# A change to a kernel

A Trainium2 kernel in raw Bass. Each change is traced through the code before it is run; then its result is given, and at the end why.

## The inputs

From the reference program:

~~~python
kernel_name = 'mk_dlrm_tower_d1_rec_r8_b34b01'
~~~

The reference program's inputs, by name, type and shape:

~~~text
r_dense_t: float32 [2048, 256]
ids: int32 [2048, 26]
tbl_0: float32 [1000, 64]
tbl_1: float32 [1000, 64]
tbl_2: float32 [1000, 64]
tbl_3: float32 [125000, 64]
tbl_4: float32 [12500, 64]
tbl_5: float32 [12500, 64]
tbl_6: float32 [12500, 64]
tbl_7: float32 [1000, 64]
tbl_8: float32 [12500, 64]
tbl_9: float32 [12500, 64]
tbl_10: float32 [1000, 64]
tbl_11: float32 [125000, 64]
tbl_12: float32 [125000, 64]
tbl_13: float32 [12500, 64]
tbl_14: float32 [12500, 64]
tbl_15: float32 [1000, 64]
tbl_16: float32 [1250, 64]
tbl_17: float32 [12500, 64]
tbl_18: float32 [1000, 64]
tbl_19: float32 [1000, 64]
tbl_20: float32 [1250, 64]
tbl_21: float32 [1000, 64]
tbl_22: float32 [1000, 64]
tbl_23: float32 [1250, 64]
tbl_24: float32 [1000, 64]
tbl_25: float32 [1250, 64]
W_top1: float32 [768, 512]
b_top1: float32 [512]
W_top2: float32 [512, 256]
b_top2: float32 [256]
W_top3: float32 [256, 1]
L0_rec_Wd: float32 [128, 256]
L0_rec_gd: float32 [128]
L0_rec_bd: float32 [128]
L0_rec_Ws: float32 [128, 64]
L0_rec_gs: float32 [128]
L0_rec_bs: float32 [128]
L0_rec_Wsi: float32 [32, 26]
L0_rec_gsi: float32 [32]
L0_rec_bsi: float32 [32]
L0_rec_Wl: float32 [512, 528]
L0_rec_gl: float32 [512]
L0_rec_bl: float32 [512]
~~~

## The kernel

This version passes the check below. Parts that the changes do not touch are left out, as marked.

~~~python
from contextlib import ExitStack
import numpy as np
import concourse.bass as bass
from concourse import mybir
F32 = mybir.dt.float32
F32R = mybir.dt.float32r
I32 = mybir.dt.int32
ALU = mybir.AluOpType
ACT = mybir.ActivationFunctionType
AX = mybir.AxisListType.X
EPS = 1e-5
VOCAB = [1000, 1000, 1000, 125000, 12500, 12500, 12500, 1000, 12500, 12500, 1000, 125000, 125000,
# ... lines 13 to 15 left out
D = 64
E = 128
NP = 32
DD = 256
ML = 512
USED = 384
H1, H2 = 512, 256
SQ = 4
GU = 8
SU = SQ * GU
UB = 4
SB = UB * SU
GB = UB * GU
NB = B // SB
NT = 13
PAIRS = (4, 3, 3, 3)
FIRST = (0, 4, 7, 10)
# ... lines 33 to 35 left out
SPAN = 6
UH = SU // 2
SLOTS = NP + 2
KC = 5
NK = 18
ZROW = NP * SLOTS
PACK = 384
# ... lines 43 to 50 left out
    at = [pair_at(p, k + 1) for k in range(NK) for p in range(NP)]
    taken, rows = set(), []
    for pair in at:
        if pair is None or pair in taken:
# ... lines 55 to 63 left out
def samples_of(t):
    return 128 * t // NF, (128 * t + 127) // NF
def parts_of_u(j):
    lo, hi = UH * j, UH * j + UH - 1
    parts = []
    for t in range(NT):
        first, last = samples_of(t)
        if first <= hi and last >= lo:
            parts.append((t, max(first, lo), min(last, hi)))
    assert parts[-1][0] < FIRST[j] + PAIRS[j]
    return parts
def dlrm_kernel(nc, a):
    scratch = nc.dram_tensor("products", (NB, UB, GU, 128, SLOTS), F32, kind="Internal").ap()
    with ExitStack() as ctx:
        def sb(name, shape, dt=F32):
            return ctx.enter_context(nc.sbuf_tensor(name, shape, dt))
        def pb(name):
            return ctx.enter_context(nc.psum_tensor(name, [128, 512], F32))
        def sem(name):
            return ctx.enter_context(nc.semaphore(name))
        eye = sb("eye", [128, 128])
# ... lines 85 to 93 left out
        bias_w = sb("bias_w", [128, E], F32R)
        bias_c = sb("bias_c", [128, SQ, SQ * NP], F32R)
# ... lines 96 to 99 left out
        wy_high = sb("wy_high", [128, E], F32R)
        wy_low = sb("wy_low", [128, E], F32R)
        gram = sb("gram", [128, 128])
# ... lines 103 to 106 left out
        wsi_c = sb("wsi_c", [128, NT * SPAN, NP])
# ... lines 108 to 115 left out
        b1z = sb("b1z", [128, 4])
        w2 = sb("w2", [128, 4, H2])
        b2 = sb("b2", [128, 2])
        w3 = sb("w3", [128, 2])
# ... lines 120 to 129 left out
        rows = sb("rows", [128, UB, GU, D])
        et = sb("et", [128, GU // 2, 128])
        prod = sb("prod", [128, GU, D])
        var_e = sb("var_e", [128, GU])
        var_g = sb("var_g", [128, GU])
        sd_e = sb("sd_e", [128, GU])
        rs_e = sb("rs_e", [128, GU])
        rows_n = sb("rows_n", [128, NT, 2, D])
        ut_high = sb("ut_high", [128, UH * NP], F32R)
        ut_low = sb("ut_low", [128, UH * NP], F32R)
        y_sq = sb("y_sq", [E, SU, NP])
        y_sum = sb("y_sum", [E, SU])
        y_sd = sb("y_sd", [E, SU])
        y_rs = sb("y_rs", [E, SU])
        feat = sb("feat", [E, UB, SU, SLOTS])
        zs = sb("zs", [128, 2, GU, SLOTS])
# ... lines 146 to 154 left out
        x_full = sb("x_full", [128, E])
        zb = sb("zb", [128, ZPAD])
        zc = sb("zc", [128, KC * 128])
        zt_high = sb("zt_high", [128, KC, 128], F32R)
        zt_low = sb("zt_low", [128, KC, 128], F32R)
        l_stat = sb("l_stat", [128, 6])
        l_mv = sb("l_mv", [128, 2])
        l_sd = sb("l_sd", [128, 1])
        l_rs = sb("l_rs", [128, 1])
        z_hat = sb("z_hat", [128, USED])
        hz = sb("hz", [128, 3, 128])
        h1 = sb("h1", [128, 4, 128])
        h2 = sb("h2", [128, 2, 128])
        y_row = sb("y_row", [1, NB, SB])
        eps_col = sb("eps_col", [128, 1])
        p_t, p_q, p_u, p_z, p_a, p_b = (pb(n) for n in ("p_t", "p_q", "p_u", "p_z", "p_a", "p_b"))
        p_y = ctx.enter_context(nc.psum_tensor("p_y", [128, 1024], F32))
        skew = zb[:, 3:3 + NP * (SLOTS + 1)].rearrange("b (p k) -> b p k", k=SLOTS + 1)
        plain = zb[:, 0:ZROW].rearrange("b (p c) -> b p c", c=SLOTS)
        diagonals = skew.rearrange("b p k -> b k p")
        slot_first = plain.rearrange("b p c -> b c p")
# ... lines 176 to 204 left out
        gathered = [sem(f"gathered{j}") for j in range(UB)]
        index_ready = sem("index_ready")
        et_put = sem("et_put")
        et_ready = sem("et_ready")
        q_done = sem("q_done")
        q_used = sem("q_used")
        var_summed = sem("var_summed")
        var_ready = sem("var_ready")
        sd_ready = sem("sd_ready")
        rs_ready = sem("rs_ready")
        rows_ready = sem("rows_ready")
        u_done = sem("u_done")
        ut_high_ready = sem("ut_high_ready")
        ut_low_ready = sem("ut_low_ready")
        y_done = sem("y_done")
        sq_ready = sem("sq_ready")
        y_summed = sem("y_summed")
        y_sd_ready = sem("y_sd_ready")
        y_rs_ready = sem("y_rs_ready")
        y_ready = sem("y_ready")
        z_done = sem("z_done")
        zs_ready = sem("zs_ready")
        z_stored = [sem(f"z_stored{m}") for m in range(2)]
        dense_x_in = sem("dense_x_in")
        dt_put = sem("dt_put")
        dt_ready = sem("dt_ready")
# ... lines 231 to 236 left out
        xt_ready = sem("xt_ready")
        zb_in = [sem(f"zb_in{quarter}") for quarter in range(UB)]
        read_begun = sem("read_begun")
        sum_put = sem("sum_put")
        zc_ready = sem("zc_ready")
        zt_done = sem("zt_done")
        zt_ready = sem("zt_ready")
        zt_low_ready = sem("zt_low_ready")
        pack_done = sem("pack_done")
        pack_ready = sem("pack_ready")
        l_done = sem("l_done")
        l_stat_ready = sem("l_stat_ready")
        l_var_ready = sem("l_var_ready")
        l_sd_ready = sem("l_sd_ready")
        l_rs_ready = sem("l_rs_ready")
        z_hat_ready = sem("z_hat_ready")
        hz_done = sem("hz_done")
        hz_ready = sem("hz_ready")
        h1_done = sem("h1_done")
        h1_half_done = sem("h1_half_done")
        h1_ready = sem("h1_ready")
        h2_done = sem("h2_done")
        h2_ready = sem("h2_ready")
# ... lines 260 to 279 stand in the diff
        FOLD = ((0, 1, 2), (3, 4))
        assert [c for chunks in FOLD for c in chunks] == list(range(KC))
        N_FIRST, N_X, N_TOP = 5, 3, 5
        block = ctx.enter_context(nc.Block())
        @block.sync
        def _(sp):
# ... lines 286 to 293 left out
            sp.dma_start(span_mask[:], a["span_mask"]).then_inc(wsi_in, 16)
            sp.dma_start(ids[:, 2:], a["ids"][:, 2:]).then_inc(ids_in, 16)
            dense = a["dense"].rearrange("(n b) d -> n b d", b=SB)
            def load_dense(i):
                sp.dma_start(dense_x[:], dense[i]).then_inc(dense_x_in, 16)
            def read_quarter(of, quarter):
# ... lines 300 to 308 stand in the diff
                        sp.wait_ge(dt_put, i + 1)
                        load_dense(i + 1)
                    if present(n, j)[2]:
                        of, quarter = (i - 1 if j < 2 else i), (j - 2) % UB
                        sp.wait_ge(zs_ready, UB * i + j - 1)
                        sp.dma_start(scratch[of, quarter].rearrange("g r c -> r g c"),
                                     zs[:, j % 2]).then_inc(z_stored[j % 2], 16)
                        if j < 2:
                            sp.wait_ge(z_stored[j % 2], 32 * i)
                            read_quarter(of, quarter)
                        if j == 3:
                            if layer:
                                sp.wait_ge(zc_ready, 2 * i)
                                sp.sem_inc(read_begun, 1)
                            for m in range(2):
                                sp.wait_ge(z_stored[m], 32 * i + 16)
                                read_quarter(of, m)
# ... lines 326 to 334 left out
            sp.wait_ge(et_put, 2)
            sp.dma_start(wl[:], a["Wl_rows"].rearrange("(c p) m -> p c m", p=128)).then_inc(wl_in, 16)
            def load_top():
                sp.dma_start(b1[:], a["b1"]).then_inc(top_weights_in, 16)
                sp.dma_start(w1[:, 3:5, :], a["W1"][ML:ML + DD, :].rearrange("(c p) m -> p c m", p=128)
                             ).then_inc(top_weights_in, 16)
# ... lines 341 to 347 stand in the diff
            sp.wait_ge(out_stored, 16)
        @block.gpsimd
        def _(pool):
            for n in range(NB):
                for j in range(UB):
                    k = UB * n + j
# ... lines 354 to 365 left out
        def _(pe):
            def hidden_1(n, m, chunks, out, start=True, stop=True):
                for c in chunks:
                    last = nc.tensor.matmul(out, w1[:, c, 128 * m:128 * m + 128],
                                            hz[:, c, :] if c < 3 else dt_all[:, n - 2, c - 3, :],
                                            start=start and c == chunks[0], stop=stop and c == chunks[-1])
                return last
            def turn_z_hat(i):
                pe.wait_ge(z_hat_ready, i - 1)
                for c in range(3):
                    last = nc.tensor.transpose(p_b[:, 128 * c:128 * c + 128], z_hat[:, 128 * c:128 * c + 128], eye[:])
                last.then_inc(hz_done, 1)
            def layer_matmuls(i, n):
                pe.wait_ge(zt_ready, i)
                pe.wait_ge(zt_low_ready, 2 * i - 1)
                if n == 1:
                    pe.wait_ge(top_ready, 1)
                for c in range(KC):
                    nc.tensor.matmul(p_b[:], zt_high[:, c, :], wk_low[:, c, :], start=c == 0, stop=False)
                for c in range(KC):
                    nc.tensor.matmul(p_b[:], zt_high[:, c, :], wk_high[:, c, :], start=False, stop=False)
                pe.wait_ge(zt_low_ready, 2 * i)
                for c in range(KC):
                    last = nc.tensor.matmul(p_b[:], zt_low[:, c, :], wk_high[:, c, :], start=False, stop=c == KC - 1)
                last.then_inc(l_done, 1)
# ... lines 391 to 394 left out
            nc.tensor.transpose(p_t[:, 0:E], wc_gs[:].rearrange("e h d -> e (h d)"), eye[:])
            nc.tensor.matmul(p_q[0:D, 0:D], wc[:], wc[:], start=True, stop=True)
            nc.tensor.matmul(p_q[D:2 * D, 0:D], wc[:], wc[:], start=True, stop=True).then_inc(wy_done, 1)
            pe.wait_ge(bs_picked, 1)
            nc.tensor.matmul(p_b[:, E:2 * E], bs_pick[:], eye[:], start=True, stop=True)
            pe.wait_ge(wsi_ready, 1)
# ... lines 401 to 409 stand in the diff
                        pe.wait_ge(gathered[j], 32 * PAIRS[j] * (i + 1))
                        after(pe, et_ready, k)
                        for m in range(PAIRS[j]):
                            last = nc.tensor.transpose(
                                p_t[:, 128 * m:128 * m + 128],
                                rows[:, j, 2 * m:2 * m + 2, :].rearrange("r g d -> r (g d)"), eye[:])
# ... lines 416 to 423 left out
                    if lag1:
# ... lines 425 to 428 left out
                        of = (j - 1) % UB
                        parts = parts_of_u(of)
# ... lines 431 to 437 left out
                        last.then_inc(u_done, 1)
                    if now:
                        pe.wait_ge(et_ready, k + 1)
                        after(pe, q_used, k)
                        for m in range(PAIRS[j]):
# ... lines 443 to 454 stand in the diff
                                                    start=c == 0, stop=c == 1)
                        last.then_inc(out_done, 1)
                    if lag1:
                        after(pe, y_ready, k - 1)
# ... lines 459 to 472 left out
                    if j == 3 and layer:
                        if n == 1:
                            pe.wait_ge(wk_summed, 1)
                        pe.wait_ge(zc_ready, 2 * i)
                        if units:
                            pe.wait_ge(xt_ready, i + 1)
# ... lines 479 to 486 stand in the diff
                        pe.wait_ge(x_weights_in, 16 * N_X)
                        for c in range(2):
                            last = nc.tensor.matmul(p_a[:, 0:E], dt[:, c, :], wd[:, c, :], start=c == 0, stop=c == 1)
                        last.then_inc(x_done, 1)
                    if lag2:
                        pe.wait_ge(y_ready, k - 1)
# ... lines 493 to 507 left out
                    if n == 0 and j >= 2:
                        if j == 2:
                            pe.wait_ge(bl_ready, 1)
                            pe.wait_ge(wl_in, 16)
                            pe.wait_ge(fold_ready, 1)
                        for c in FOLD[j - 2]:
# ... lines 514 to 529 stand in the diff
                                last = nc.tensor.matmul(p_b[:, 128 * m:128 * m + 128],
# ... lines 531 to 586 stand in the diff
                nc.scalar.activation(h1[:, m, :], of, ACT.Relu, bias=b1z[:, m:m + 1]).then_inc(h1_ready, 1)
            def relu_2(m, of):
                nc.scalar.activation(h2[:, m, :], of[:, 128 * m:128 * m + 128], ACT.Relu, bias=b2[:, m:m + 1]).then_inc(h2_ready, 1)
            def put_out(i, of):
                nc.scalar.copy(y_row[:, i - 2, :], of[0:1, 256:384]).then_inc(out_ready, 1)
# ... lines 592 to 600 stand in the diff
                        act.wait_ge(et_put, k + 1)
# ... lines 602 to 613 stand in the diff
                        act.wait_ge(u_done, k)
                        after(act, y_done, k - 1)
                        nc.scalar.copy(ut_high[:], p_u[:]).then_inc(ut_high_ready, 1)
                    if j == 3 and layer:
                        for quarter in range(UB):
                            act.wait_ge(zb_in[quarter], 16 * i)
                        act.wait_ge(sum_put, i)
                        after(act, pack_done, i - 1)
                        nc.scalar.copy(zc[:, 0:NK * NP].rearrange("b (k p) -> b k p", p=NP), diagonals[:, 0:NK, :]
# ... lines 623 to 639 stand in the diff
                        act.wait_ge(xt_done, i + 1)
# ... lines 641 to 652 stand in the diff
                        act.wait_ge(var_ready, k + 1)
                        m = 2 * PAIRS[j]
                        nc.scalar.activation(sd_e[:, 0:m], var_g[:, 0:m], ACT.Sqrt).then_inc(sd_ready, 1)
                    if j == 3 and layer:
                        act.wait_ge(zt_done, i)
# ... lines 658 to 670 left out
                    if j == 0 and units:
                        act.wait_ge(x_var_ready, i + 1)
                        nc.scalar.activation(x_sd[:], x_mv[:, 1:2], ACT.Sqrt, bias=eps_col[:]).then_inc(x_sd_ready, 1)
                    if n == 1 and j == 3:
                        act.wait_ge(top_ready, 1)
                    if (n, j) in ((0, 3), (1, 1)):
                        if n == 1:
                            act.wait_ge(wk_summed, 1)
# ... lines 679 to 711 stand in the diff
            nc.vector.tensor_tensor(index[:, 0, 0:PAIRS[0], :], ids[:, 1, 0:PAIRS[0], :], row_base[:, 0:PAIRS[0], :], ALU.add
                                    ).then_inc(index_ready, 1)
            nc.vector.tensor_tensor(index[:, 0, PAIRS[0]:, :], ids[:, 1, PAIRS[0]:, :], row_base[:, PAIRS[0]:, :], ALU.add
                                    ).then_inc(index_ready, 1)
            nc.vector.memset(eps_col[:], EPS).then_inc(prepared, 1)
            nc.vector.memset(gram[:], 0.0).then_inc(prepared, 1)
# ... lines 718 to 813 left out
            def normalize_layer(i):
                dve.wait_ge(l_done, i - 1)
                nc.vector.bn_stats(l_stat[:], p_b[:]).then_inc(l_stat_ready, 1)
                dve.wait_ge(top_weights_in, 16 * N_TOP)
                dve.wait_ge(l_stat_ready, i - 1)
                nc.vector.bn_aggr(l_mv[:], l_stat[:]).then_inc(l_var_ready, 1)
                dve.wait_ge(l_sd_ready, i - 1)
                nc.vector.reciprocal(l_rs[:], l_sd[:]).then_inc(l_rs_ready, 1)
# ... lines 822 to 833 stand in the diff
                        nc.vector.tensor_tensor(ut_low[:], p_u[:], ut_high[:].bitcast(F32), ALU.subtract).then_inc(ut_low_ready, 1)
                    if now:
                        dve.wait_ge(q_done, k + 1)
                        m = 2 * PAIRS[j]
                        nc.vector.tensor_tensor(prod[:, 0:m].rearrange("r g d -> r (g d)"), p_q[:, 0:D * m],
                                                rows[:, j, 0:m, :].rearrange("r g d -> r (g d)"), ALU.mult).then_inc(q_used, 1)
# ... lines 840 to 887 left out
                    if j == 3 and units:
                        after(dve, zc_ready, 2 * i)
                        nc.vector.tensor_reduce(skew[:, NP - 1:NP, 16], x_full[:], AX, ALU.add).then_inc(sum_put, 1)
                    if n == 0 and j == 1:
                        prepare_fold()
                    if n == 0 and 1 <= j < 3 or n == 1 and j == 0:
# ... lines 894 to 900 stand in the diff
    from concourse.bass_utils import run_bass_kernel_spmd as _run
    x = {k: np.asarray(v) for k, v in inputs.items()}
    pairs = interaction_rows()
    wl_cols = np.concatenate([x["L0_rec_Wl"].T, np.zeros((1, ML), np.float32)])
    first = np.array([r[1] for r in pairs]).reshape(KC, 128).T
# ... lines 906 to 908 left out
    at = np.arange(NT * 128)
# ... lines 910 to 964 left out
~~~

## The check

Each version is built for the chip and then run in the instruction-level simulator with its race detector on. The run must end, and the outputs must be finite and agree with the reference within bounds. A version can fail by a data race, a semaphore race, a deadlock, NaN or inf, wrong values, a read of memory that it has not written, or a refusal by the build. The simulator fills memory that was never written with NaN and refuses most reads of bytes that still belong to an earlier tile.

## Change 1, to the kernel above

~~~diff
--- before.py
+++ after.py
@@ -260,20 +260,23 @@
         out_done = sem("out_done")
         out_ready = sem("out_ready")
         out_stored = sem("out_stored")
+        LAST_H1 = (p_y[:, 0:128], p_y[:, 128:256], p_y[:, 512:640], p_t[:, 0:128])
+        LAST_H2 = (p_q[:, 0:128], p_z[:, 0:128])
+        zc_shared = sem("zc_shared")
+        h1_shared = sem("h1_shared")
+        h2_shared = sem("h2_shared")
         def after(eng, semaphore, count):
             if not isinstance(count, int) or count > 0:
                 eng.wait_ge(semaphore, count)
         def stages(n):
             return n < NB, 1 <= n <= NB, 2 <= n
-        def iterations(eng, body, peel=False):
-            body(0, 0)
-            body(1, 1)
-            with eng.Fori(2, NB - 1 if peel else NB) as i:
-                body(i, 2)
-            if peel:
-                body(NB - 1, NB - 1)
-            body(NB, NB)
-            body(NB + 1, NB + 1)
+        def iterations(eng, body, ending):
+            body(0, 0, range(UB))
+            body(1, 1, range(UB))
+            with eng.Fori(2, NB - 1) as i:
+                body(i, 2, range(UB))
+            body(NB - 1, NB - 1, range(UB - 1))
+            ending()
         def present(n, j):
             units, layer, _ = stages(n)
             return units, (layer if j < 1 else units), (layer if j < 2 else units)
@@ -300,9 +303,9 @@
                 sp.sem_inc(read_begun, 1)
                 sp.dma_start(zb[SU * quarter:SU * quarter + SU, 0:ZROW],
                              scratch[of, quarter].rearrange("g (s p) c -> (g s) (p c)", s=SQ)).then_inc(zb_in[quarter], 16)
-            def body(i, n):
+            def body(i, n, js):
                 units, layer, top = stages(n)
-                for j in range(UB):
+                for j in js:
                     if n == 0 and j == 3:
                         load_top()
                     if j == 2 and n < NB - 1:
@@ -341,7 +344,24 @@
                 sp.dma_start(w2[:], a["W2"].rearrange("(c p) m -> p c m", p=128)).then_inc(top_weights_in, 16)
                 sp.dma_start(b2[:], a["b2"]).then_inc(top_weights_in, 16)
                 sp.dma_start(w3[:], a["W3"]).then_inc(top_weights_in, 16)
-            iterations(sp, body, peel=True)
+            def store(of, quarter):
+                sp.wait_ge(zs_ready, UB * of + quarter + 1)
+                sp.dma_start(scratch[of, quarter].rearrange("g r c -> r g c"),
+                             zs[:, quarter % 2]).then_inc(z_stored[quarter % 2], 16)
+            def ending():
+                of = NB - 1
+                store(of, 1)
+                sp.wait_ge(zc_ready, 2 * of)
+                sp.sem_inc(read_begun, 1)
+                for m in range(2):
+                    sp.wait_ge(z_stored[m], 32 * of + 16)
+                    read_quarter(of, m)
+                store(of, 2)
+                store(of, 3)
+                for m in range(2):
+                    sp.wait_ge(z_stored[m], 32 * of + 32)
+                    read_quarter(of, 2 + m)
+            iterations(sp, body, ending)
             sp.wait_ge(out_ready, NB)
             sp.dma_start(a["out"].rearrange("(a b) c -> a (b c)", a=1),
                          y_row[:].rearrange("p n b -> p (n b)")).then_inc(out_stored, 16)
@@ -401,9 +421,9 @@
             nc.tensor.matmul(p_u[:, 0:SQ * NP], row_pick[:], wsi_c[:, 0:SQ, :].rearrange("r s p -> r (s p)"),
                              start=True, stop=True).then_inc(c_picked, 1)
             pe.wait_ge(units_ready, 1)
-            def body(i, n):
+            def body(i, n, js):
                 units, layer, top = stages(n)
-                for j in range(UB):
+                for j in js:
                     k = UB * i + j
                     now, lag1, lag2 = present(n, j)
                     if now:
@@ -443,12 +463,12 @@
                             last = nc.tensor.matmul(p_q[:, 128 * m:128 * m + 128], et[:, m, :], gram[:],
                                                     start=True, stop=True)
                         last.then_inc(q_done, 1)
-                    if j == 0 and top and n < NB:
+                    if j == 0 and top:
                         turn_z_hat(i)
                     if j == 2 and units:
                         pe.wait_ge(x_ready, i + 1)
                         nc.tensor.transpose(p_a[:, 128:256], x_full[:], eye[:]).then_inc(xt_done, 1)
-                    if j == 3 and top and n < NB:
+                    if j == 3 and top:
                         pe.wait_ge(h2_ready, 2 * (i - 1))
                         for c in range(2):
                             last = nc.tensor.matmul(p_b[0:1, 256:384], w3[:, c:c + 1], h2[:, c, :],
@@ -479,8 +499,7 @@
                         for c in range(KC - 1):
                             last = nc.tensor.transpose(p_a[:, 128 * c:128 * c + 128], zc[:, 128 * c:128 * c + 128], eye[:])
                         last.then_inc(zt_done, 1)
-                        if n < NB:
-                            after(pe, out_ready, i - 1)
+                        after(pe, out_ready, i - 1)
                         nc.tensor.transpose(p_b[:, PACK:PACK + 128], zc[:, 512:640], eye[:]).then_inc(pack_done, 1)
                     if j == 0 and units:
                         pe.wait_ge(dt_ready, 2 * (i + 1))
@@ -514,16 +533,16 @@
                             last = nc.tensor.matmul(p_b[:], fold[:, c, :], wl[:, c, :], start=c == 0, stop=c == KC - 1)
                         if j == 3:
                             last.then_inc(fold_done, 1)
-                    if j == 0 and top and n < NB:
+                    if j == 0 and top:
                         pe.wait_ge(dt_ready, 2 * (i - 1))
                         pe.wait_ge(hz_ready, i - 1)
                         for m in range(2):
                             hidden_1(i, m, (0, 1, 2, 3, 4), p_b[:, 128 * m:128 * m + 128])
-                    if j == 1 and top and n < NB:
+                    if j == 1 and top:
                         for m in range(2, 4):
                             last = hidden_1(i, m, (0, 1, 2, 3, 4), p_b[:, 128 * m:128 * m + 128])
                         last.then_inc(h1_done, 1)
-                    if j == 2 and top and n < NB:
+                    if j == 2 and top:
                         pe.wait_ge(h1_ready, 4 * (i - 1))
                         for m in range(2):
                             for c in range(4):
@@ -531,56 +550,150 @@
                                                         w2[:, c, 128 * m:128 * m + 128], h1[:, c, :],
                                                         start=c == 0, stop=c == 3)
                         last.then_inc(h2_done, 1)
-                    if j == 0 and n == NB:
-                        layer_matmuls(NB - 1, NB - 1)
-                    if j == 1 and n == NB:
-                        turn_z_hat(NB)
-                        pe.wait_ge(dt_ready, 2 * NB)
-                        pe.wait_ge(hz_ready, NB - 1)
-                        for m in range(4):
-                            last = hidden_1(NB, m, (0, 1, 2, 3, 4), p_y[:, 128 * m:128 * m + 128])
-                        last.then_inc(h1_done, 1)
-                    if j == 2 and n == NB:
-                        pe.wait_ge(h1_ready, 4 * (NB - 1))
-                        for m in range(2):
-                            for c in range(4):
-                                last = nc.tensor.matmul(p_y[:, 512 + 128 * m:640 + 128 * m],
-                                                        w2[:, c, 128 * m:128 * m + 128], h1[:, c, :],
-                                                        start=c == 0, stop=c == 3)
-                        last.then_inc(h2_done, 1)
-                    if j == 3 and n == NB:
-                        pe.wait_ge(h2_ready, 2 * (NB - 1))
-                        for c in range(2):
-                            last = nc.tensor.matmul(p_u[0:1, 256:384], w3[:, c:c + 1], h2[:, c, :], start=c == 0, stop=c == 1)
-                        last.then_inc(out_done, 1)
-                    if j == 3 and layer and n != NB - 1:
+                    if j == 3 and layer:
                         layer_matmuls(i, n)
-                    if j == 0 and n == NB + 1:
-                        for m in range(4):
-                            hidden_1(NB + 1, m, (3, 4), p_y[:, 512 * (m // 2) + 128 * (m % 2):512 * (m // 2) + 128 * (m % 2) + 128],
-                                     start=m % 2 == 0, stop=False)
-                        turn_z_hat(NB + 1)
-                        pe.wait_ge(hz_ready, NB)
-                        for m in range(4):
-                            last = hidden_1(NB + 1, m, (0, 1, 2),
-                                            p_y[:, 512 * (m // 2) + 128 * (m % 2):512 * (m // 2) + 128 * (m % 2) + 128],
-                                            start=False, stop=m % 2 == 1)
-                            if m % 2 == 1:
-                                last.then_inc(h1_half_done, 1)
-                    if j == 2 and n == NB + 1:
-                        pe.wait_ge(h1_ready, 4 * NB)
-                        for m in range(2):
-                            for c in range(4):
-                                last = nc.tensor.matmul(p_q[:, 128 * m:128 * m + 128],
-                                                        w2[:, c, 128 * m:128 * m + 128], h1[:, c, :],
-                                                        start=c == 0, stop=c == 3)
-                        last.then_inc(h2_done, 1)
-                    if j == 3 and n == NB + 1:
-                        pe.wait_ge(h2_ready, 2 * NB)
-                        for c in range(2):
-                            last = nc.tensor.matmul(p_u[0:1, 256:384], w3[:, c:c + 1], h2[:, c, :], start=c == 0, stop=c == 1)
-                        last.then_inc(out_done, 1)
-            iterations(pe, body, peel=True)
+            def partial_sums(of, parts, first):
+                for at, (t, lo, hi) in enumerate(parts):
+                    w = SPAN * t - samples_of(t)[0]
+                    last = nc.tensor.matmul(
+                        p_u[:, NP * (lo - UH * of):NP * (hi + 1 - UH * of)],
+                        rows_n[:, t, :, :].rearrange("r h d -> r (h d)"),
+                        wsi_c[:, w + lo:w + hi + 1, :].rearrange("r s p -> r (s p)"),
+                        start=first and at == 0, stop=parts[at] == parts_of_u(of)[-1], skip_group_check=True)
+                return last
+            def bias_of_y(half_at):
+                for h in range(2):
+                    nc.tensor.matmul(half_at[h], bias_w[D * h:D * h + D, :],
+                                     bias_c[D * h:D * h + D].rearrange("r s c -> r (s c)"),
+                                     start=True, stop=False)
+            def high_of_y(half_at):
+                for w in (wy_low, wy_high):
+                    for h in range(2):
+                        nc.tensor.matmul(half_at[h], w[D * h:D * h + D, :],
+                                         ut_high[D * h:D * h + D, :], start=False, stop=False)
+            def low_of_y(half_at):
+                for h in range(2):
+                    last = nc.tensor.matmul(half_at[h], wy_high[D * h:D * h + D, :],
+                                            ut_low[D * h:D * h + D, :], start=False, stop=True)
+                last.then_inc(y_done, 1)
+            def products(unit, last_of_y):
+                pe.wait_ge(y_ready, last_of_y)
+                pe.wait_ge(zs_ready, unit)
+                for g in range(GU):
+                    for s in range(SQ):
+                        f = feat[:, unit % UB, GU * s + g, :]
+                        last = nc.tensor.matmul(p_z[32 * s:32 * s + 32, SLOTS * g:SLOTS * g + SLOTS],
+                                                f[:, 2:SLOTS], f, start=True, stop=True)
+                last.then_inc(z_done, 1)
+            def turn_products(c, out):
+                return nc.tensor.transpose(out, zc[:, 128 * c:128 * c + 128], eye[:])
+            def hidden_1_half(n, half, chunks, start, stop):
+                for m in (2 * half, 2 * half + 1):
+                    last = hidden_1(n, m, chunks, p_y[:, 512 * half + 128 * (m % 2):512 * half + 128 * (m % 2) + 128],
+                                    start=start and m % 2 == 0, stop=stop and m % 2 == 1)
+                return last
+            def hidden_2(m, c):
+                return nc.tensor.matmul(p_q[:, 128 * m:128 * m + 128], w2[:, c, 128 * m:128 * m + 128], h1[:, c, :],
+                                        start=c == 0, stop=c == 3)
+            def result(out):
+                for c in range(2):
+                    last = nc.tensor.matmul(out, w3[:, c:c + 1], h2[:, c, :], start=c == 0, stop=c == 1)
+                last.then_inc(out_done, 1)
+            def ending():
+                i, k = NB - 1, UB * NB - 1
+                in_p_y = (p_y[:, 0:512], p_y[:, 512:1024])
+                in_p_t_p_q = (p_t[:], p_q[:])
+                pe.wait_ge(gathered[3], 32 * PAIRS[3] * NB)
+                pe.wait_ge(et_ready, k)
+                for m in range(PAIRS[3]):
+                    last = nc.tensor.transpose(
+                        p_t[:, 128 * m:128 * m + 128],
+                        rows[:, 3, 2 * m:2 * m + 2, :].rearrange("r g d -> r (g d)"), eye[:])
+                last.then_inc(et_put, 1)
+                pe.wait_ge(rows_ready, k)
+                pe.wait_ge(ut_low_ready, k - 1)
+                partial_sums(2, parts_of_u(2)[:2], True)
+                pe.wait_ge(et_ready, k + 1)
+                pe.wait_ge(q_used, k)
+                for m in range(PAIRS[3]):
+                    last = nc.tensor.matmul(p_q[:, 128 * m:128 * m + 128], et[:, m, :], gram[:], start=True, stop=True)
+                last.then_inc(q_done, 1)
+                partial_sums(2, parts_of_u(2)[2:], False).then_inc(u_done, 1)
+                pe.wait_ge(y_ready, k - 1)
+                bias_of_y(in_p_y)
+                pe.wait_ge(zc_ready, 2 * i - 1)
+                pe.wait_ge(xt_ready, NB)
+                for c in range(KC - 1):
+                    last = turn_products(c, p_a[:, 128 * c:128 * c + 128])
+                last.then_inc(zt_done, 1)
+                pe.wait_ge(ut_high_ready, k)
+                high_of_y(in_p_y)
+                pe.wait_ge(ut_low_ready, k)
+                low_of_y(in_p_y)
+                products(k - 2, k - 1)
+                pe.wait_ge(h2_ready, 2 * (i - 1))
+                result(p_b[0:1, 256:384])
+                pe.wait_ge(rows_ready, k + 1)
+                partial_sums(3, parts_of_u(3), True).then_inc(u_done, 1)
+                pe.wait_ge(q_used, k + 1)
+                bias_of_y(in_p_t_p_q)
+                pe.wait_ge(zc_ready, 2 * i)
+                pe.wait_ge(out_ready, i - 1)
+                turn_products(KC - 1, p_b[:, PACK:PACK + 128]).then_inc(pack_done, 1)
+                pe.wait_ge(ut_high_ready, k + 1)
+                high_of_y(in_p_t_p_q)
+                pe.wait_ge(ut_low_ready, k + 1)
+                low_of_y(in_p_t_p_q)
+                layer_matmuls(i, i)
+                products(k - 1, k)
+                hidden_1_half(NB, 0, (3, 4), True, False)
+                hidden_1_half(NB, 1, (3, 4), True, False)
+                products(k, k + 2)
+                turn_z_hat(NB)
+                pe.wait_ge(hz_ready, NB - 1)
+                for half in range(2):
+                    hidden_1_half(NB, half, (0, 1, 2), False, True).then_inc(h1_half_done, 1)
+                for c in range(4):
+                    pe.wait_ge(h1_ready, 4 * (NB - 2) + c + 1)
+                    hidden_2(0, c)
+                for c in range(4):
+                    last = hidden_2(1, c)
+                last.then_inc(h2_done, 1)
+                for m in range(4):
+                    hidden_1(NB + 1, m, (3, 4), LAST_H1[m], start=m != 1, stop=False)
+                pe.wait_ge(h2_ready, 2 * (NB - 1))
+                result(p_u[0:1, 256:384])
+                for c in range(KC - 1):
+                    if c == 0:
+                        pe.wait_ge(zc_ready, 2 * i + 1)
+                    if c == 2:
+                        pe.wait_ge(zc_shared, 1)
+                    last = turn_products(c, p_a[:, 128 * c:128 * c + 128])
+                last.then_inc(zt_done, 1)
+                pe.wait_ge(zc_ready, 2 * i + 3)
+                turn_products(KC - 1, p_b[:, PACK:PACK + 128]).then_inc(pack_done, 1)
+                layer_matmuls(NB, NB)
+                turn_z_hat(NB + 1)
+                pe.wait_ge(hz_ready, NB)
+                for m in range(4):
+                    last = hidden_1(NB + 1, m, (0, 1, 2), LAST_H1[m], start=False, stop=m != 0)
+                    if m != 0:
+                        last.then_inc(h1_half_done, 1)
+                for c in range(4):
+                    if c == 0:
+                        pe.wait_ge(h1_ready, 4 * (NB - 1) + 2)
+                    elif c == 2:
+                        pe.wait_ge(h1_shared, 1)
+                    elif c == 3:
+                        pe.wait_ge(h1_ready, 4 * (NB - 1) + 3)
+                    for m in range(2):
+                        last = nc.tensor.matmul(LAST_H2[m], w2[:, c, 128 * m:128 * m + 128], h1[:, c, :],
+                                                start=c == 0, stop=c == 3)
+                last.then_inc(h2_done, 1)
+                pe.wait_ge(h2_ready, 2 * (NB - 1) + 1)
+                pe.wait_ge(h2_shared, 1)
+                result(p_u[0:1, 256:384])
+            iterations(pe, body, ending)
         @block.scalar
         def _(act):
             def relu_1(m, of):
@@ -592,9 +705,9 @@
             act.wait_ge(units_ready, 1)
             nc.scalar.activation(x_sd[:], eps_col[:], ACT.Sqrt).then_inc(table_loaded, 1)
             act.wait_ge(table_loaded, 1)
-            def body(i, n):
+            def body(i, n, js):
                 units, layer, top = stages(n)
-                for j in range(UB):
+                for j in js:
                     k = UB * i + j
                     now, lag1, lag2 = present(n, j)
                     if now:
@@ -602,12 +715,12 @@
                         after(act, q_done, k)
                         nc.scalar.copy(et[:, 0:PAIRS[j], :].rearrange("d m r -> d (m r)"), p_t[:, 0:128 * PAIRS[j]]
                                        ).then_inc(et_ready, 1)
-                    if j == 3 and top and n < NB:
+                    if j == 3 and top:
                         act.wait_ge(h2_done, i - 1)
                         after(act, out_done, i - 2)
                         relu_2(0, p_b)
                         relu_2(1, p_b)
-                    if j == 0 and top and n < NB:
+                    if j == 0 and top:
                         act.wait_ge(l_var_ready, i - 1)
                         nc.scalar.activation(l_sd[:], l_mv[:, 1:2], ACT.Sqrt, bias=eps_col[:]).then_inc(l_sd_ready, 1)
                     if lag1:
@@ -623,17 +736,12 @@
                                        ).then_inc(zc_ready, 1)
                         nc.scalar.copy(zc[:, NK * NP:].rearrange("b (k p) -> b k p", p=NP), slot_first[:, 0:2, :]
                                        ).then_inc(zc_ready, 1)
-                    if j == 3 and n == NB:
-                        act.wait_ge(h2_done, NB - 1)
-                        after(act, out_done, NB - 2)
-                        relu_2(0, p_y[:, 512:])
-                        relu_2(1, p_y[:, 512:])
                     if j == 0 and units:
                         act.wait_ge(dt_put, i + 1)
                         after(act, x_done, i)
                         nc.scalar.copy(dt[:].rearrange("d c b -> d (c b)"), p_a[:, 0:DD]).then_inc(dt_ready, 1)
                         nc.scalar.copy(dt_all[:, i].rearrange("d c b -> d (c b)"), p_a[:, 0:DD]).then_inc(dt_ready, 1)
-                    if j == 0 and top and n < NB:
+                    if j == 0 and top:
                         act.wait_ge(hz_done, i - 1)
                         nc.scalar.copy(hz[:].rearrange("d c b -> d (c b)"), p_b[:, 0:USED]).then_inc(hz_ready, 1)
                     if j == 2 and units:
@@ -641,12 +749,12 @@
                         after(act, z_done, UB * i)
                         nc.scalar.copy(feat[:].rearrange("e u (s g) c -> e c u g s", s=SQ)[:, 0],
                                        p_a[:, 128:256].rearrange("e (u g s) -> e u g s", s=SQ, u=UB)).then_inc(xt_ready, 1)
-                    if j == 2 and top and n < NB:
+                    if j == 2 and top:
                         act.wait_ge(h1_done, i - 1)
                         after(act, h2_done, i - 2)
                         for m in range(4):
                             relu_1(m, p_b[:, 128 * m:128 * m + 128])
-                    if j == 3 and top and n < NB:
+                    if j == 3 and top:
                         act.wait_ge(out_done, i - 1)
                         put_out(i, p_b)
                     if now:
@@ -679,33 +787,87 @@
                         for c in range(KC - 1) if n == 0 else (KC - 1,):
                             act.wait_ge(wk_ready, c + 1)
                             nc.scalar.copy(wk_high[:, c, :], wk[:, c, :]).then_inc(wk_high_ready, 1)
-                    if j == 1 and n == NB or j == 0 and n == NB + 1:
-                        act.wait_ge(l_var_ready, i - 1)
-                        nc.scalar.activation(l_sd[:], l_mv[:, 1:2], ACT.Sqrt, bias=eps_col[:]).then_inc(l_sd_ready, 1)
-                        act.wait_ge(hz_done, i - 1)
-                        nc.scalar.copy(hz[:].rearrange("d c b -> d (c b)"), p_b[:, 0:USED]).then_inc(hz_ready, 1)
-                    if j == 2 and n == NB:
-                        act.wait_ge(h1_done, NB - 1)
-                        after(act, h2_done, NB - 2)
-                        for m in range(4):
-                            relu_1(m, p_y[:, 128 * m:128 * m + 128])
-                    if j == 3 and n == NB:
-                        act.wait_ge(out_done, NB - 1)
-                        put_out(NB, p_u)
-                    if j == 2 and n == NB + 1:
-                        act.wait_ge(h1_half_done, 1)
-                        relu_1(0, p_y[:, 0:128])
-                        relu_1(1, p_y[:, 128:256])
-                        act.wait_ge(h1_half_done, 2)
-                        relu_1(2, p_y[:, 512:640])
-                        relu_1(3, p_y[:, 640:768])
-                    if j == 3 and n == NB + 1:
-                        act.wait_ge(h2_done, NB)
-                        relu_2(0, p_q)
-                        relu_2(1, p_q)
-                        act.wait_ge(out_done, NB)
-                        put_out(NB + 1, p_u)
-            iterations(act, body)
+            def ending():
+                i, k = NB - 1, UB * NB - 1
+                act.wait_ge(et_put, k + 1)
+                act.wait_ge(q_done, k)
+                nc.scalar.copy(et[:, 0:PAIRS[3], :].rearrange("d m r -> d (m r)"), p_t[:, 0:128 * PAIRS[3]]
+                               ).then_inc(et_ready, 1)
+                for quarter in range(UB):
+                    act.wait_ge(zb_in[quarter], 16 * i)
+                act.wait_ge(sum_put, i)
+                act.wait_ge(pack_done, i - 1)
+                nc.scalar.copy(zc[:, 0:NK * NP].rearrange("b (k p) -> b k p", p=NP), diagonals[:, 0:NK, :]
+                               ).then_inc(zc_ready, 1)
+                act.wait_ge(u_done, k)
+                act.wait_ge(y_done, k - 1)
+                nc.scalar.copy(ut_high[:], p_u[:]).then_inc(ut_high_ready, 1)
+                act.wait_ge(var_ready, k + 1)
+                m = 2 * PAIRS[3]
+                nc.scalar.activation(sd_e[:, 0:m], var_g[:, 0:m], ACT.Sqrt).then_inc(sd_ready, 1)
+                act.wait_ge(h2_done, i - 1)
+                act.wait_ge(out_done, i - 2)
+                relu_2(0, p_b)
+                relu_2(1, p_b)
+                nc.scalar.copy(zc[:, NK * NP:].rearrange("b (k p) -> b k p", p=NP), slot_first[:, 0:2, :]
+                               ).then_inc(zc_ready, 1)
+                act.wait_ge(zt_done, i)
+                act.wait_ge(l_done, i - 1)
+                nc.scalar.copy(zt_high[:, 0:4, :].rearrange("r c b -> r (c b)"), p_a[:]).then_inc(zt_ready, 1)
+                act.wait_ge(y_done, k)
+                act.wait_ge(y_summed, k - 1)
+                nc.scalar.activation(y_sq[:].rearrange("e b p -> e (b p)"), p_y[:], ACT.Square).then_inc(sq_ready, 1)
+                act.wait_ge(out_done, i - 1)
+                put_out(i, p_b)
+                act.wait_ge(z_done, k - 1)
+                act.wait_ge(z_stored[1], 16 * 2 * i)
+                nc.scalar.copy(zs[:, 1].rearrange("r g c -> r (g c)"), p_z[:, 0:GU * SLOTS]).then_inc(zs_ready, 1)
+                act.wait_ge(u_done, k + 1)
+                nc.scalar.copy(ut_high[:], p_u[:]).then_inc(ut_high_ready, 1)
+                act.wait_ge(y_summed, k)
+                nc.scalar.activation(y_sd[:], y_sum[:], ACT.Sqrt, bias=eps_col[:], scale=1.0 / NP).then_inc(y_sd_ready, 1)
+                act.wait_ge(y_done, k + 1)
+                for h, at in ((0, p_t), (1, p_q)):
+                    nc.scalar.activation(y_sq[:, UH * h:UH * h + UH].rearrange("e b p -> e (b p)"), at[:], ACT.Square
+                                         ).then_inc(sq_ready, 1)
+                act.wait_ge(y_summed, k + 2)
+                nc.scalar.activation(y_sd[:], y_sum[:], ACT.Sqrt, bias=eps_col[:], scale=1.0 / NP).then_inc(y_sd_ready, 1)
+                act.wait_ge(z_done, k)
+                act.wait_ge(z_stored[0], 16 * (2 * NB - 1))
+                nc.scalar.copy(zs[:, 0].rearrange("r g c -> r (g c)"), p_z[:, 0:GU * SLOTS]).then_inc(zs_ready, 1)
+                act.wait_ge(z_done, k + 1)
+                act.wait_ge(z_stored[1], 16 * (2 * NB - 1))
+                nc.scalar.copy(zs[:, 1].rearrange("r g c -> r (g c)"), p_z[:, 0:GU * SLOTS]).then_inc(zs_ready, 1)
+                def norm_and_turn(n):
+                    act.wait_ge(l_var_ready, n)
+                    nc.scalar.activation(l_sd[:], l_mv[:, 1:2], ACT.Sqrt, bias=eps_col[:]).then_inc(l_sd_ready, 1)
+                    act.wait_ge(hz_done, n)
+                    nc.scalar.copy(hz[:].rearrange("d c b -> d (c b)"), p_b[:, 0:USED]).then_inc(hz_ready, 1)
+                norm_and_turn(NB - 1)
+                for quarter in range(UB):
+                    act.wait_ge(zb_in[quarter], 16 * NB)
+                act.wait_ge(sum_put, NB)
+                act.wait_ge(pack_done, i)
+                nc.scalar.copy(zc[:, 0:256].rearrange("b (k p) -> b k p", p=NP), diagonals[:, 0:8, :]).then_inc(zc_ready, 1)
+                nc.scalar.copy(zc[:, 512:NK * NP].rearrange("b (k p) -> b k p", p=NP), diagonals[:, 16:NK, :]).then_inc(zc_ready, 1)
+                nc.scalar.copy(zc[:, NK * NP:].rearrange("b (k p) -> b k p", p=NP), slot_first[:, 0:2, :]
+                               ).then_inc(zc_ready, 1)
+                act.wait_ge(out_done, NB - 1)
+                put_out(NB, p_u)
+                act.wait_ge(zt_done, NB)
+                act.wait_ge(l_done, NB - 1)
+                nc.scalar.copy(zt_high[:, 0:4, :].rearrange("r c b -> r (c b)"), p_a[:]).then_inc(zt_ready, 1)
+                norm_and_turn(NB)
+                act.wait_ge(h1_half_done, 3)
+                relu_1(0, LAST_H1[0])
+                relu_1(1, LAST_H1[1])
+                act.wait_ge(h1_half_done, 5)
+                relu_1(3, LAST_H1[3])
+                act.wait_ge(h2_done, NB)
+                nc.scalar.activation(h2[:, 0, :], LAST_H2[0], ACT.Relu, bias=b2[:, 0:1]).then_inc(h2_ready, 1)
+                act.wait_ge(out_done, NB)
+                put_out(NB + 1, p_u)
+            iterations(act, body, ending)
         @block.vector
         def _(dve):
             dve.wait_ge(ids_first_in, 16)
@@ -822,12 +984,12 @@
                 dve.wait_ge(l_rs_ready, i - 1)
                 nc.vector.tensor_scalar(z_hat[:], p_b[:, 0:USED], l_mv[:, 0:1], l_rs[:], ALU.subtract, ALU.mult
                                 ).then_inc(z_hat_ready, 1)
-            def body(i, n):
+            def body(i, n, js):
                 units, layer, top = stages(n)
-                for j in range(UB):
+                for j in js:
                     k = UB * i + j
                     now, lag1, _ = present(n, j)
-                    if j == 0 and top and n < NB or j == 1 and n == NB or j == 0 and n == NB + 1:
+                    if j == 0 and top:
                         normalize_layer(i)
                     if lag1:
                         dve.wait_ge(ut_high_ready, k)
@@ -894,7 +1056,87 @@
                         prepare_layers(j - 1 if n == 0 else 2)
                     if n == 1 and 1 <= j < 3:
                         prepare_layers(j + 2)
-            iterations(dve, body)
+            def lower_turned(n):
+                dve.wait_ge(pack_done, n)
+                dve.wait_ge(l_done, n - 1)
+                nc.vector.tensor_copy(zt_high[:, KC - 1, :], p_b[:, PACK:PACK + 128]).then_inc(pack_ready, 1)
+                dve.wait_ge(pack_ready, n)
+                nc.vector.tensor_tensor(zt_low[:, KC - 1, :], p_b[:, PACK:PACK + 128],
+                                        zt_high[:, KC - 1, :].bitcast(F32), ALU.subtract).then_inc(zt_low_ready, 1)
+                dve.wait_ge(zt_ready, n)
+                nc.vector.tensor_tensor(zt_low[:, 0:KC - 1, :].rearrange("r c b -> r (c b)"), p_a[:],
+                                        zt_high[:, 0:KC - 1, :].rearrange("r c b -> r (c b)").bitcast(F32),
+                                        ALU.subtract).then_inc(zt_low_ready, 1)
+            def relu_by_dve(out, of, bias):
+                return nc.vector.tensor_scalar(out, of, bias, 0.0, ALU.add, ALU.max)
+            def ending():
+                i, k = NB - 1, UB * NB - 1
+                m = 2 * PAIRS[3]
+                dve.wait_ge(q_done, k + 1)
+                nc.vector.tensor_tensor(prod[:, 0:m].rearrange("r g d -> r (g d)"), p_q[:, 0:D * m],
+                                        rows[:, 3, 0:m, :].rearrange("r g d -> r (g d)"), ALU.mult).then_inc(q_used, 1)
+                dve.wait_ge(q_used, k + 1)
+                nc.vector.tensor_reduce(var_e[:, 0:m], prod[:, 0:m], AX, ALU.add).then_inc(var_summed, 1)
+                dve.wait_ge(var_summed, k + 1)
+                nc.vector.tensor_scalar(var_g[:, 0:m], var_e[:, 0:m], 0.0, EPS, ALU.max, ALU.add).then_inc(var_ready, 1)
+                dve.wait_ge(ut_high_ready, k)
+                nc.vector.tensor_tensor(ut_low[:], p_u[:], ut_high[:].bitcast(F32), ALU.subtract).then_inc(ut_low_ready, 1)
+                dve.wait_ge(sd_ready, k + 1)
+                nc.vector.reciprocal(rs_e[:, 0:m], sd_e[:, 0:m]).then_inc(rs_ready, 1)
+                dve.wait_ge(rs_ready, k + 1)
+                dve.wait_ge(u_done, k)
+                nc.vector.tensor_tensor(
+                    rows_n[:, FIRST[3]:FIRST[3] + PAIRS[3]].rearrange("r t h d -> r (t h) d"), rows[:, 3, 0:m, :],
+                    rs_e[:, 0:m].unsqueeze(2).to_broadcast([128, m, D]), ALU.mult).then_inc(rows_ready, 1)
+                lower_turned(i)
+                dve.wait_ge(ut_high_ready, k + 1)
+                nc.vector.tensor_tensor(ut_low[:], p_u[:], ut_high[:].bitcast(F32), ALU.subtract).then_inc(ut_low_ready, 1)
+                dve.wait_ge(sq_ready, k)
+                nc.vector.tensor_reduce(y_sum[:], y_sq[:], AX, ALU.add).then_inc(y_summed, 1)
+                dve.wait_ge(y_sd_ready, k)
+                nc.vector.reciprocal(y_rs[:], y_sd[:]).then_inc(y_rs_ready, 1)
+                for h in range(2):
+                    dve.wait_ge(sq_ready, k + 1 + h)
+                    nc.vector.tensor_reduce(y_sum[:, UH * h:UH * h + UH],
+                                            y_sq[:, UH * h:UH * h + UH], AX, ALU.add).then_inc(y_summed, 1)
+                dve.wait_ge(y_rs_ready, k)
+                dve.wait_ge(z_done, k - UB)
+                nc.vector.tensor_tensor(feat[:, 2, :, 2:SLOTS], p_y[:].rearrange("e (b p) -> e b p", p=NP),
+                                        y_rs[:].unsqueeze(2).to_broadcast([E, SU, NP]), ALU.mult).then_inc(y_ready, 1)
+                dve.wait_ge(y_sd_ready, k + 1)
+                dve.wait_ge(y_ready, k)
+                nc.vector.reciprocal(y_rs[:], y_sd[:]).then_inc(y_rs_ready, 1)
+                dve.wait_ge(y_rs_ready, k + 1)
+                dve.wait_ge(z_done, k + 1 - UB)
+                for h, at in ((0, p_t), (1, p_q)):
+                    b = slice(UH * h, UH * h + UH)
+                    nc.vector.tensor_tensor(feat[:, 3, b, 2:SLOTS], at[:].rearrange("e (b p) -> e b p", p=NP),
+                                            y_rs[:, b].unsqueeze(2).to_broadcast([E, UH, NP]), ALU.mult).then_inc(y_ready, 1)
+                normalize_layer(NB)
+                dve.wait_ge(zc_ready, 2 * i)
+                nc.vector.tensor_reduce(skew[:, NP - 1:NP, 16], x_full[:], AX, ALU.add).then_inc(sum_put, 1)
+                dve.wait_ge(h2_done, NB - 2)
+                for half in range(2):
+                    dve.wait_ge(h1_half_done, 1 + half)
+                    for n in (2 * half, 2 * half + 1):
+                        at = 512 * half + 128 * (n % 2)
+                        relu_by_dve(h1[:, n, :], p_y[:, at:at + 128], b1z[:, n:n + 1]).then_inc(h1_ready, 1)
+                dve.wait_ge(out_done, NB - 2)
+                dve.wait_ge(h2_done, NB - 1)
+                for n in range(2):
+                    relu_by_dve(h2[:, n, :], p_q[:, 128 * n:128 * n + 128], b2[:, n:n + 1]).then_inc(h2_ready, 1)
+                for quarter in range(UB):
+                    dve.wait_ge(zb_in[quarter], 16 * NB)
+                dve.wait_ge(zt_done, i)
+                nc.vector.tensor_copy(zc[:, 256:512].rearrange("b (k p) -> b k p", p=NP), diagonals[:, 8:16, :]
+                                      ).then_inc(zc_shared, 1)
+                lower_turned(NB)
+                normalize_layer(NB + 1)
+                dve.wait_ge(h1_half_done, 4)
+                relu_by_dve(h1[:, 2, :], LAST_H1[2], b1z[:, 2:3]).then_inc(h1_shared, 1)
+                dve.wait_ge(h2_done, NB)
+                relu_by_dve(h2[:, 1, :], LAST_H2[1], b2[:, 1:2]).then_inc(h2_shared, 1)
+            iterations(dve, body, ending)
 _TABLES = [f"tbl_{f}" for f in range(NF)]
 def kernel(**inputs):
     import concourse.bacc as _bacc
~~~

### Trace

1. Hunks, in order.
   - Setup: adds `LAST_H1` (p_y banks 0 and 1, p_t), `LAST_H2` (p_q, p_z) and three semaphores. `iterations` now ends after j = 2 of trip NB-1 and calls `ending()`.
   - SP: `store`, two groups of zb reads; `z_stored`, `zb_in`, `zs_ready`.
   - PE: drops the NB and NB+1 bodies and the `n < NB` guards; a straight-line `ending` uses all eight banks.
   - ACT: a straight-line ending covering et, zc, ut_high, y_sq, zs, hz, h1, h2.
   - DVE: the same, plus relus, half reductions and a share of the zc copy.

2. Where does the body stop? Let i = NB-1 and k = 4·NB-1. The last body step has k-1: lag1 did unit k-2, lag2 did unit k-3. So `u_done` and `y_done` stand at k-1, `z_done` at k-2 and `zs_ready` at k-2. The ending starts with unit k's et, unit k-1's sums and `products(k-2, k-1)`, which continues these counts.

3. SP. For NB = 4 as an example, k = 15. The body stored unit 12, so `z_stored[0]` = 16·7 = 32·3+16. `store(3,1)` waits `zs_ready` 14, which is unit 13. ACT's zs copies wait `16 * 2 * i` = 96 (odd units 1..11, six of them), then `16 * (2 * NB - 1)` = 112 twice. Reads of quarters 0 and 1 follow `zc_ready` 2i, so zb's old readers are done. The last two reads wait 128. Each `z_stored` DMA follows a wait on the one before it, through the zs copy, so partial increments do not mix.

4. First PE stretch. Can p_u be overwritten early? `pe.wait_ge(ut_low_ready, k - 1)` precedes `partial_sums(2, ...[:2], True)`; `ut_low` follows `ut_high`, so both readers are past. The second part has `start` False and continues the group; the intervening `p_q` matmuls are in another bank. For unit k, `ut_low_ready` k was waited for, and rows come through `rows_ready` k+1. DVE writes tiles 10..12 after `u_done` k.

5. Does y in p_t and p_q collide? `bias_of_y(in_p_t_p_q)` follows `et_ready` k+1 (p_t read by ACT) and `q_used` k+1 (p_q read by DVE). Each half fills one 512-column bank, from separate row halves. ut_high's second write waits for `y_done` k, which covers PE, and PE had `ut_low_ready` k, which covers DVE's read. ut_low's second write comes through `ut_high_ready` k+1.

6. The normalization chain. Unit k-1: `sq_ready` k, `y_summed` k, `y_sd_ready` k, y_rs, feat slot 2, `y_ready` k. Unit k: ACT squares write y_sq after `y_summed` k; DVE reduces the halves at `sq_ready` k+1 and k+2, after `y_sd_ready` k, so y_sum's ACT reader is past. ACT rewrites y_sd after `y_summed` k+2, which queues behind DVE's reciprocal of the old y_sd; the Trainium skill gives VectorE a strict FIFO. y_rs is rewritten after `y_ready` k. The feat waits k-4 and k-3 are the previous users of slots 2 and 3. `y_ready` ends at k+2, as `products(k, k + 2)` expects.

7. Could the order lock? PE waits `out_ready` i-1 before packing. ACT's `put_out` needs `zt_done` i, `l_done` i-1, `y_done` k, `y_summed` k-1 and `out_done` i-1; PE raised all its own before that wait. DVE's `lower_turned(i)` needs `pack_done` i, and PE raises it before waiting `ut_low_ready` k+1. `products(k-1)` needs `zs_ready` k-1, the copy of k-2, whose store count was already reached. No cycle here.

8. Batch NB's layer. `layer_matmuls(i, i)` overwrites p_b after `zt_low_ready` 2i-1, when DVE has read the packed columns, and after `out_ready` i-1. DVE's normalize reads p_b, `z_hat_ready` NB-1 releases the transposes, ACT copies hz, `hz_ready` NB-1 releases PE.
   Hidden halves: m = 0 opens p_y bank 0 with `start`, m = 1 does not. Is m = 1 then adding to stale data? `first_mm` clears bits over the whole 2 KiB bank (the Trainium skill, PSUM page), so m = 1 overwrites first. The partials follow `products(k-1, k)`, so p_y's y readers are done.

9. DVE's relus for NB. `h1_ready` was 4(NB-2); DVE adds four and `hidden_2(0, c)` waits `4 * (NB - 2) + c + 1`. DVE reads p_y bank 0 after `h1_half_done` 1 while PE writes bank 1: different banks. p_q is free by `y_ready` k+2. The h2 writes wait `out_done` NB-2, the earlier `result`. The new `tensor_scalar` takes a per-partition bias and an immediate. The lines that write b1z are left out; ACT and the earlier batches already used it.

10. The split zc. ACT writes columns 0:256, 512:576 and 576:640 after `pack_done` i; DVE writes 256:512 after `zt_done` i. PE reads chunks 0 and 1 after `zc_ready` 2i+1, chunks 2 and 3 after `zc_shared`, and chunk 4 after 2i+3. Does DVE's sum write touch the DMA's bytes? It is column 3+31·35+16 = 1104, and ZROW is 1088. DVE's diagonals 8:16 end at 1103. ACT reads diagonal 16 after `sum_put` NB. p_a is reusable: PE had `zt_ready` i and `zt_low_ready` 2i.

11. The last batch. `LAST_H1` partials rewrite p_y after `h1_ready` 4(NB-1) was waited for, and p_t after `y_ready` k+2. `start=m != 1` opens bank 0, bank 1 and p_t; m = 1 shares bank 0. `h1_half_done` goes 3, 4, 5: ACT reads bank 0 at 3, DVE bank 1 at 4, ACT p_t at 5. Chunk waits are +2, `h1_shared`, +3, matching ACT's order 0, 1, 3.
   Is p_z still being copied when `LAST_H2[1]` writes it? No direct wait for `zs_ready` k+1 is printed, but PE waited `zc_ready` 2i+1, raised by a later ACT instruction on its FIFO, itself behind `zb_in[3]`, which needs that store. Ordered. p_q's DVE reader is closed by `h2_ready` 2(NB-1).

12. Final counts. `out_done` goes NB-2, NB-1, NB. The second write of p_u follows `h2_ready` 2(NB-1)+1, which ACT raises after `put_out(NB, p_u)`. `out_ready` reaches NB with y_row indices up to NB-1. hz is rewritten after `hz_done` NB, behind the previous hidden matmuls. h2 is rewritten after `h2_done` NB, behind the first p_u result; matmuls complete in program order.

13. Left-out lines (index production, pool waits, DVE's body middle) cannot be checked; nothing printed conflicts with them. The riskiest new access is the write to p_z by `LAST_H2`, closed by `pe.wait_ge(zc_ready, 2 * i + 1)` through ACT's order. No count, bank or order fault appears, so the forecast is a pass.

Verdict before the run: it passes the check (chance of passing: 82 in 100).

### Result

The version passed the check. It also gave the right result on a Trainium2 chip.

## Why change 1 passed

A near version failed with a data race:

~~~text
PsumBankConflict: PSUM bank conflict (core 0): Activation READ(p_y) and the earlier DVE READ(p_y) both use PSUM bank 6, partitions 0-31, and nothing orders them: the earlier instruction is DVE instruction #871 and engine Activation is only synchronized with DVE instructions through #870.
[cut]
~~~

From that version to this one:

~~~diff
--- before.py
+++ after.py
@@ -261,4 +261,6 @@
         out_ready = sem("out_ready")
         out_stored = sem("out_stored")
+        LAST_H1 = (p_y[:, 0:128], p_y[:, 128:256], p_y[:, 512:640], p_t[:, 0:128])
+        LAST_H2 = (p_q[:, 0:128], p_z[:, 0:128])
         zc_shared = sem("zc_shared")
         h1_shared = sem("h1_shared")
@@ -658,6 +660,6 @@
                     last = hidden_2(1, c)
                 last.then_inc(h2_done, 1)
-                hidden_1_half(NB + 1, 0, (3, 4), True, False)
-                hidden_1_half(NB + 1, 1, (3, 4), True, False)
+                for m in range(4):
+                    hidden_1(NB + 1, m, (3, 4), LAST_H1[m], start=m != 1, stop=False)
                 pe.wait_ge(h2_ready, 2 * (NB - 1))
                 result(p_u[0:1, 256:384])
@@ -674,13 +676,18 @@
                 turn_z_hat(NB + 1)
                 pe.wait_ge(hz_ready, NB)
-                for half in range(2):
-                    hidden_1_half(NB + 1, half, (0, 1, 2), False, True).then_inc(h1_half_done, 1)
-                for half in range(2):
-                    pe.wait_ge(h1_ready, 4 * (NB - 1) + half + 1)
-                    pe.wait_ge(h1_shared, half + 1)
+                for m in range(4):
+                    last = hidden_1(NB + 1, m, (0, 1, 2), LAST_H1[m], start=False, stop=m != 0)
+                    if m != 0:
+                        last.then_inc(h1_half_done, 1)
+                for c in range(4):
+                    if c == 0:
+                        pe.wait_ge(h1_ready, 4 * (NB - 1) + 2)
+                    elif c == 2:
+                        pe.wait_ge(h1_shared, 1)
+                    elif c == 3:
+                        pe.wait_ge(h1_ready, 4 * (NB - 1) + 3)
                     for m in range(2):
-                        for c in (2 * half, 2 * half + 1):
-                            last = nc.tensor.matmul(p_q[:, 128 * m:128 * m + 128], w2[:, c, 128 * m:128 * m + 128], h1[:, c, :],
-                                                    start=c == 0 and m == 0, stop=c == 3 and m == 1)
+                        last = nc.tensor.matmul(LAST_H2[m], w2[:, c, 128 * m:128 * m + 128], h1[:, c, :],
+                                                start=c == 0, stop=c == 3)
                 last.then_inc(h2_done, 1)
                 pe.wait_ge(h2_ready, 2 * (NB - 1) + 1)
@@ -852,9 +859,11 @@
                 nc.scalar.copy(zt_high[:, 0:4, :].rearrange("r c b -> r (c b)"), p_a[:]).then_inc(zt_ready, 1)
                 norm_and_turn(NB)
-                for half in range(2):
-                    act.wait_ge(h1_half_done, 3 + half)
-                    relu_1(2 * half, p_y[:, 512 * half:512 * half + 128])
+                act.wait_ge(h1_half_done, 3)
+                relu_1(0, LAST_H1[0])
+                relu_1(1, LAST_H1[1])
+                act.wait_ge(h1_half_done, 5)
+                relu_1(3, LAST_H1[3])
                 act.wait_ge(h2_done, NB)
-                relu_2(0, p_q)
+                nc.scalar.activation(h2[:, 0, :], LAST_H2[0], ACT.Relu, bias=b2[:, 0:1]).then_inc(h2_ready, 1)
                 act.wait_ge(out_done, NB)
                 put_out(NB + 1, p_u)
@@ -1124,10 +1133,8 @@
                 lower_turned(NB)
                 normalize_layer(NB + 1)
-                for half in range(2):
-                    dve.wait_ge(h1_half_done, 3 + half)
-                    at = 512 * half + 128
-                    relu_by_dve(h1[:, 2 * half + 1, :], p_y[:, at:at + 128], b1z[:, 2 * half + 1:2 * half + 2]).then_inc(h1_shared, 1)
+                dve.wait_ge(h1_half_done, 4)
+                relu_by_dve(h1[:, 2, :], LAST_H1[2], b1z[:, 2:3]).then_inc(h1_shared, 1)
                 dve.wait_ge(h2_done, NB)
-                relu_by_dve(h2[:, 1, :], p_q[:, 128:256], b2[:, 1:2]).then_inc(h2_shared, 1)
+                relu_by_dve(h2[:, 1, :], LAST_H2[1], b2[:, 1:2]).then_inc(h2_shared, 1)
             iterations(dve, body, ending)
 _TABLES = [f"tbl_{f}" for f in range(NF)]
~~~

The easiest place to break is the last batch's h1 relus, which ACT and DVE share. In the near version both engines waited for the same count, `3 + half`, and read the same bank. ACT read `p_y[:, 512 * half:512 * half + 128]` and DVE read `p_y[:, at:at + 128]` with `at = 512 * half + 128`. The columns are disjoint but the bank is one.

The message names Activation READ(p_y) against DVE READ(p_y) in bank 6. This is likely the half 0 pair, since six one-bank tensors are allocated before `p_y`. The deciding rule is in the message and in the Trainium skill's PSUM page: two engines may not use one bank and quadrant unordered, reads included.

Here `LAST_H1 = (p_y[:, 0:128], p_y[:, 128:256], p_y[:, 512:640], p_t[:, 0:128])` gives each engine its own banks. ACT relus 0 and 1 in `p_y`'s first bank and 3 in `p_t`. DVE relus only 2, in `p_y`'s second bank.

`LAST_H2` does the same for the h2 pair. The near version had both engines read `p_q` after `h2_done` NB, a second same-bank pair that its message does not show. The two engines now read `p_q` and `p_z`. `start=m != 1` fits the layout: m = 0 and 1 share one bank and are opened once.

The trace in hindsight. The forecast was right. Step 11 decided it: counts 3, 4 and 5 and the banks behind them recount correctly, with ACT on `p_y`'s first bank and on `p_t`, and DVE on the second bank. It did not ask whether ACT and DVE may read one bank together, nor pair the final h2 reads of `p_q` and `p_z`. Step 13 named the `p_z` write as riskiest; that write is ordered as stated, but the near version broke on the relus' shared bank. The pass settles the doubts on lock-up in step 7 and on `p_z` in step 11. Steps 9 and 13 left unprinted lines open: the b1z writes, the index production, the pool waits and the middle of DVE's body.

To carry over. When a change splits the evacuation of matmul outputs between ACT and DVE on the same semaphore count, check that their concurrent PSUM reads lie in different banks; disjoint columns of one bank are not enough. Then check that, where groups on disjoint columns are open at once in one bank and quadrant with no memset to 0 before them, as m = 0 and 1 of `LAST_H1` are, they are opened exactly once between them, by the first matmul issued there.
